# A change to a kernel

A Trainium2 kernel in raw Bass. Each change is traced through the code before it is run; then its result is given, and at the end why.

## The inputs

From the reference program:

~~~python
kernel_name = 'mk_prb_d2_jaxref_r8_3d2618'
~~~

The reference program's inputs, by name, type and shape:

~~~text
L0_attn_x: float32 [16, 512, 128]
L0_attn_wq_w: float32 [128, 128]
L0_attn_wk_w: float32 [128, 128]
L0_attn_wv_w: float32 [128, 128]
L0_attn_q_norm_w: float32 [128]
L0_attn_k_norm_w: float32 [128]
L0_attn_alpha_w: float32 [1, 8192]
L0_attn_theta_w: float32 [1, 8192]
L0_attn_eta_w: float32 [1, 8192]
L0_attn_mem_w0: float32 [256, 128]
L0_attn_mem_w1: float32 [128, 256]
L0_attn_mem_ln_w: float32 [128]
L0_ffn_conv_w: float32 [128, 128, 3]
L0_ffn_conv_b: float32 [128]
L0_ffn_wqkv: float32 [384, 128]
L0_ffn_bqkv: float32 [384]
L0_ffn_wo: float32 [128, 128]
L0_ffn_bo: float32 [128]
L0_ffn_ln1_g: float32 [128]
L0_ffn_ln1_b: float32 [128]
L0_ffn_gate_w: float32 [128, 8]
L0_ffn_gate_b: float32 [8]
L0_ffn_w1: float32 [8, 128, 512]
L0_ffn_b1: float32 [8, 512]
L0_ffn_w2: float32 [8, 512, 128]
L0_ffn_b2: float32 [8, 128]
L0_ffn_ln2_g: float32 [128]
L0_ffn_ln2_b: float32 [128]
L1_attn_Wqkv_w: float32 [384, 128]
L1_attn_Wqkv_b: float32 [384]
L1_attn_conv_w: float32 [128, 128, 3]
L1_attn_conv_b: float32 [128]
L1_attn_out_w: float32 [128, 128]
L1_attn_out_b: float32 [128]
L1_ffn_gate_weight: float32 [32, 128]
L1_ffn_gate_up_proj: float32 [32, 192, 128]
L1_ffn_down_proj: float32 [32, 128, 96]
~~~

## The kernel

This version passes the check below. Parts that the changes do not touch are left out, as marked.

~~~python
from contextlib import ExitStack
from dataclasses import dataclass
import concourse.bass as bass
from concourse import mybir
F32 = mybir.dt.float32
BF16 = mybir.dt.bfloat16
I32 = mybir.dt.int32
ACT = mybir.ActivationFunctionType
ALU = mybir.AluOpType
X = mybir.AxisListType.X
P = 128
D = 128
NB = 16
# ... lines 14 to 16 left out
N = NB * S
# ... lines 18 to 21 left out
H = 16
DH = 8
# ... lines 24 to 30 left out
CAP = 128
ROWS = N + CAP
HALF = P // 2
# ... lines 34 to 49 left out
PLACE = {name: (part, sum(w for _, w in columns[:n]), width)
         for part, columns in COLUMNS.items() for n, (name, width) in enumerate(columns)}
WIDTH = {part: sum(w for _, w in columns) for part, columns in COLUMNS.items()}
class Semaphores(ExitStack):
    def __init__(self):
        super().__init__()
        self.made = []
    def enter_context(self, semaphore):
        self.made.append(super().enter_context(semaphore))
        return self.made[-1]
    def clear(self, sp):
        for sem in self.made:
            sp.sem_clear(sem)
class Signal:
    def __init__(self, ctx, nc, name, per=1, first=0, unit=1):
        self.sem = ctx.enter_context(nc.semaphore(name))
# ... lines 66 to 68 left out
class Own:
    column = None
    def __init__(self, ctx, nc, name, engine, per, first=0):
        self.sem = ctx.enter_context(nc.semaphore(name))
# ... lines 73 to 75 left out
    def done(self, instruction):
        self.k += 1
        instruction.then_inc(self.sem, 1)
        self.engine.wait_ge(self.sem, self.i * self.per + (self.first + self.k))
# ... lines 80 to 85 left out
    for _ in range(3):
# ... lines 87 to 120 left out
class OwnSteps:
    def __init__(self, ctx, nc, name, engine):
        self.sem = ctx.enter_context(nc.semaphore(name))
        self.engine, self.k = engine, 0
    def done(self, instruction):
        self.k += 1
        instruction.then_inc(self.sem, 1)
        self.engine.wait_ge(self.sem, self.k)
    def hold(self, nc):
        nc.vector.memset(Own.column, 0.0)
def learn(nc, ctx0, K, ps, bank, x, xnt_d, mem, memw1t, consts, load_consts, load_layer0):
    with ExitStack() as ctx:
        def sb(name, shape, dt=F32):
            return ctx.enter_context(nc.sbuf_tensor("m_" + name, shape, dt))
# ... lines 135 to 143 left out
        xt = sb("xt", [P, CT * P])
# ... lines 145 to 189 left out
        x_loaded = [sig(f"x_loaded{i}", per=2, unit=16) for i in range(2)]
# ... lines 191 to 273 left out
        with nc.Block() as block:
            @block.sync
            def _(sp):
                def load(n):
                    for b in range(2):
                        sp.dma_start(xin[n % 2][b * CHUNK:(b + 1) * CHUNK, :, :],
                                     x.rearrange("(t b) s d -> b s t d", b=2)[b, n * CHUNK:(n + 1) * CHUNK, :, :]
                                     ).then_inc(x_loaded[n % 2].sem, 16)
                def store(n, h):
                    sp.wait_ge(xt_copied.sem, xt_copied.at(n, h + 1))
                    sp.dma_start(xnt_d.rearrange("(b d) s -> d b s", d=D)[:, h * CT:(h + 1) * CT, n * CHUNK:(n + 1) * CHUNK],
                                 xt[:, h * HW:(h + 1) * HW].rearrange("p (b s) -> p b s", s=CHUNK)).then_inc(xt_stored.sem, 16)
# ... lines 286 to 298 left out
            def _(pe):
# ... lines 300 to 464 left out
            def _(act):
# ... lines 466 to 474 left out
                def copy_xt(n, h):
# ... lines 476 to 479 left out
                    nc.scalar.activation(xt[:, h * HW:(h + 1) * HW], bank[4 + h], ACT.Copy).then_inc(xt_copied.sem, 1)
# ... lines 481 to 517 left out
                def gate_tanh(n):
# ... lines 519 to 522 left out
                    nc.scalar.activation(tg[:, CT:GATES], logits_ps(n)[:, CT:GATES], ACT.Tanh, scale=0.5 / NB).then_inc(tg_ready.sem, 1)
# ... lines 524 to 533 left out
                def less_two(s, h):
                    act.wait_ge(h_ready.sem, h_ready.at(s, h + 1))
                    nc.scalar.activation(dz[:, part(h), :], hid[:, part(h), :], ACT.Copy, bias=-2.0).then_inc(less_ready.sem, 1)
# ... lines 537 to 632 left out
            def _(pool):
# ... lines 634 to 695 left out
            def _(dve):
                own = OwnSteps(ctx0, nc, "m_own", dve)
                def sums(n):
                    dve.wait_ge(x_loaded[n % 2].sem, x_loaded[n % 2].at(n // 2, 2))
# ... lines 700 to 833 left out
class Ring:
    def __init__(self, ctx, nc, name, banks):
        self.ready = ctx.enter_context(nc.semaphore(name + "_ready"))
        self.free = ctx.enter_context(nc.semaphore(name + "_free"))
# ... lines 838 to 841 left out
    def bank(self, *job):
        return self.banks[self.index[job] % len(self.banks)]
    def count(self, *job):
        return self.index[job] + 1
    def room(self, *job):
        return max(0, self.index[job] + 1 - len(self.banks))
class Attention:
    def __init__(self, ctx, csem, nc, K, ps, bank, name, causal, turns, n_keys, side="left"):
        def sb(n, shape, dt=F32):
            return ctx.enter_context(nc.sbuf_tensor(f"{name}_{n}", shape, dt, side=side))
        def sig(n):
            return csem.enter_context(nc.semaphore(f"{name}_{n}"))
        self.nc, self.K, self.bank, self.causal, self.turns = nc, K, bank, causal, turns
        self.name, self.n_keys, self.ahead = name, n_keys, side == "right"
        self.m = Ring(csem, nc, name + "_m", [ps[:, 0:2, :], ps[:, 2:4, :]])
        self.s = Ring(csem, nc, name + "_s", [bank[4], bank[5], bank[6]])
        self.acc = bank[7]
        self.qk = sb("qk", [P, 2, S])
# ... lines 860 to 872 left out
        self.fresh = []
# ... lines 874 to 881 left out
        self.rows_cleared = sig("rows_cleared")
# ... lines 883 to 887 left out
    def late(self, ctx):
        def sb(n, shape, dt=F32):
            return ctx.enter_context(self.nc.sbuf_tensor(f"{self.name}_{n}", shape, dt))
        self.v += [sb(f"v{n}", [P, T, GAP + H * 32]) for n in range(1, self.n_keys)]
        self.maxima = [sb(f"maxima{n}", [P, groups * HG * T]) for n, groups in enumerate((EARLY, G - EARLY))]
        self.shift = [sb(f"shift{n}", [groups * HG * T, 2, P], BF16) for n, groups in enumerate((EARLY, G - EARLY))]
# ... lines 894 to 907 left out
    def cleared(self, p):
        return sum(turn <= p for turn, _, _ in self.fresh)
    def prepared(self, p):
        return sum((kind == "keys") + 1 if self.causal else 2 * (kind == "keys") for turn, kind, _ in self.fresh if turn == p)
    def together(self, s):
        return self.causal and s % T >= T // 2
# ... lines 914 to 926 left out
    def plan(self, more_m, more_s, turns):
        for p in turns:
            for s in range(SLOTS):
                if self.has(p):
                    for j in self.heads(s, 0):
                        self.s.add("exp", p, s, j)
                jobs = [("shift", *job) for job in self.moved(p, s)] + [("context", *job) for job in self.ended(p, s)] + more_m(p, s)
                maxima = [("max", p + 1, s, u) for u in self.units(s)] if self.has(p + 1) else []
                for job in maxima[0:1] + jobs + maxima[1:]:
                    self.m.add(*job)
                if s == WHOLE and self.has(p - 1):
                    self.s.add("whole", p - 1)
                for job in more_s(p, s):
                    self.s.add(*job)
                if self.has(p) and 1 in self.units(s):
                    for j in self.heads(s, 1):
                        self.s.add("exp", p, s, j)
    def pool_setup(self, pool):
        nc = self.nc
        nc.gpsimd.memset(self.one[:, :], 1.0).then_inc(self.tables_ready, 1)
        if self.causal:
            nc.gpsimd.memset(self.cover[:, :, :, :], 0.0).then_inc(self.covers_ready, 1)
            pool.wait_ge(self.covers_ready, 1)
            nc.gpsimd.memset(self.cover[:, 0, :, 0:HALF], 1.0)
            nc.gpsimd.memset(self.cover[:, 1, :, HALF:P], COVER).then_inc(self.covers_ready, 1)
            pool.wait_ge(self.covers_ready, 2)
            own_tile = self.K("tiles", 0, T)[0:P // PITCH, :].unsqueeze(2).broadcast_to([P // PITCH, T, P])
            shift_row = self.K("tiles", T, 1)[0:P // PITCH, :].unsqueeze(2).broadcast_to([P // PITCH, T, P])
            nc.gpsimd.tensor_tensor(self.covers[:, 1], self.cover[:, 1], own_tile, ALU.mult).then_inc(self.covers_ready, 1)
            nc.gpsimd.tensor_tensor(self.covers[:, 0], self.cover[:, 0], own_tile, ALU.mult).then_inc(self.covers_ready, 1)
            pool.wait_ge(self.covers_ready, 3)
            nc.gpsimd.tensor_tensor(self.covers[:, 1], self.covers[:, 1], shift_row, ALU.add).then_inc(self.covers_ready, 1)
# ... lines 959 to 963 left out
    def pool_value(self, pool, n):
        nc, v = self.nc, self.v[n]
# ... lines 966 to 974 stand in the diff
        part = [x[:, 0:n, :] for x in self.part]
# ... lines 976 to 983 stand in the diff
        pool.wait_ge(self.parted, 4 * p + 2)
        nc.gpsimd.tensor_copy(part[1], rest).then_inc(self.parted, 1)
        pool.wait_ge(self.parted, 4 * p + 3)
        nc.gpsimd.tensor_tensor(part[2], rest, part[1], ALU.subtract).then_inc(self.parted, 1)
    def sync_fresh(self, sp, p):
        for n, (turn, kind, x) in enumerate(self.fresh):
            if turn != p:
                continue
            sp.wait_ge(self.rows_cleared, n + 1)
            if self.causal:
                sp.wait_ge(self.covers_ready, 5)
                cover = self.covers[:, int(kind == "keys")].rearrange("r t p -> r (t p)")
                sp.dma_start(x[PARTS::PITCH, :, :], cover.unsqueeze(1).broadcast_to([P // PITCH, H // 2, S])).then_inc(self.fresh_loaded[p], 16)
            if kind == "keys":
                sp.wait_ge(self.tables_ready, 1)
                for w in range(int(self.causal), 2):
                    sp.dma_start(x[SHIFT + w::HALF, :, :], self.one[0:2, :].unsqueeze(1).broadcast_to([2, H // 2, S])
                                 ).then_inc(self.fresh_loaded[p], 16)
# ... lines 1002 to 1005 left out
    def sync_rows(self, sp, p):
        self.sync_fresh(sp, p)
        self.sync_parts(sp, p)
    def sync_parts(self, sp, p):
        sp.wait_ge(self.parted, 4 * p + 4)
        for r in range(PARTS):
            self.query_row(sp, p, r)
            if self.turns[p].first and (p or self.ahead):
                self.key_row(sp, p, r)
    def sync_shift(self, sp, p, n):
        groups = slice(0, 2 * EARLY) if n == 0 else slice(2 * EARLY, 2 * G)
        if p < BUFFERS and self.causal:
# ... lines 1018 to 1022 left out
    def tensor_maxima(self, pe, p, s, u):
        nc, (g, t) = self.nc, divmod(s, T)
        if s == 0 and u == 0:
# ... lines 1026 to 1028 left out
            if p == 0 and self.causal:
                pe.wait_ge(self.tables_ready, 2)
        if self.causal:
            t = T - 1 - t
        w = (t + 1) * P if self.causal else S
        out, qa, ka = self.m.bank("max", p, s, u), self.queries(p), self.keys(p)
        pe.wait_ge(self.m.free, self.m.room("max", p, s, u))
        for k in range(2) if self.together(s) else (0,):
            hh, k0 = 2 * g + u + k, k * w
            for half in range(2):
                rows = slice(half * HALF, half * HALF + SHIFT)
                last = nc.tensor.matmul(out[:, half, k0:k0 + w], qa[rows, hh, t * P:(t + 1) * P], ka[rows, hh, 0:w], start=True, stop=not self.causal)
            if self.causal:
                for n in range(2):
                    for half in range(2):
                        rows = slice(half * HALF, (half + 1) * HALF)
                        k1 = k0 + t * P + n * HALF
                        last = nc.tensor.matmul(out[:, half, k1:k1 + HALF], self.pick[n][rows, :], self.qmask[rows, :], start=False, stop=n == 1)
# ... lines 1047 to 1052 left out
    def tensor_scores(self, pe, p, s, u):
# ... lines 1054 to 1056 left out
        q0 = t * P if self.causal else 0
# ... lines 1058 to 1079 left out
    def tensor_values(self, pe, p, s):
        nc, (g, t) = self.nc, divmod(s, T)
        pe.wait_ge(self.s.free, self.s.count("exp", p, s, self.heads(s, self.units(s)[-1])[-1]))
        if s == 0:
            pe.wait_ge(self.m.free, self.m.count("v", self.turns[p].batch))
        pair, odd = divmod(g, 2)
        if t == 0 and odd == 0:
            pe.wait_ge(self.c_copied, p * PAIRS + pair)
        q0 = t * P if self.causal else 0
        for j in range(HG):
            column = GAP + (pair * 2 * HG + 2 * j + odd) * 32 - GAP * odd
            last = nc.tensor.matmul(self.acc[32 * j:32 * (j + 1), q0:S], self.values(p)[:, t, column:column + 32],
                                    self.prob[:, s % 2, j, q0:S], start=odd == 0 and t == 0, stop=odd == 1 and t == T - 1)
        last.then_inc(self.pv_ready, 1)
# ... lines 1094 to 1130 left out
    def scalar_exponentials(self, act, p, s, u):
        if u == 0 and p * SLOTS + s >= 2:
            act.wait_ge(self.pv_ready, p * SLOTS + s - 1)
        q0 = s % T * P if self.causal else 0
# ... lines 1135 to 1148 left out
    def scalar_rows(self, act):
        act.wait_ge(self.rows_cleared, self.cleared(0))
# ... lines 1151 to 1163 left out
                self.scalar_context(act, *job)
        if p == -2:
            self.scalar_rows(act)
# ... lines 1167 to 1175 stand in the diff
        dve.wait_ge(self.parted, 2)
# ... lines 1177 to 1183 stand in the diff
            t = T - 1 - t
        w = (t + 1) * P if self.causal else S
        if g < EARLY:
# ... lines 1187 to 1217 left out
    def vector_values(self, dve, batch, bias):
        src = self.m.bank("v", batch)[:, 0, :].rearrange("p (t h d) -> p t h d", t=T, d=DH)
        out = self.v[batch % len(self.v)][:, :, GAP:].rearrange("p t (h x) -> p t h x", x=32)[:, :, :, 0:DH]
        bias = bias.rearrange("p (h d) -> p h d", d=DH).unsqueeze(1).broadcast_to([P, T, H, DH])
        if batch < len(self.v):
            dve.wait_ge(self.values_cleared, 2 * (batch + 1))
        dve.wait_ge(self.m.ready, self.m.count("v", batch))
        self.nc.vector.tensor_tensor(out, src, bias, ALU.add).then_inc(self.m.free, 1)
# ... lines 1226 to 1241 left out
class Mix:
    def __init__(self, ctx, ctx0, nc):
        def sb(name, shape, dt=F32):
            return ctx.enter_context(nc.sbuf_tensor("a_" + name, shape, dt))
# ... lines 1246 to 1251 left out
        self.zero_ready = sig("zero_ready")
        self.zero_stored = sig("zero_stored", unit=16)
# ... lines 1254 to 1266 left out
        self.my_copied = sig("my_copied", first=-1)
# ... lines 1268 to 1284 left out
        self.xn2_ready = sig("xn2_ready")
# ... lines 1286 to 1295 left out
def attend0(nc, ctx0, K, ps, bank, a, x, mem, memw1t, consts_loaded, learned, xnt_d, xc_d, ctxt_d):
    with ExitStack() as ctx:
        def sb(name, shape, dt=F32):
            return ctx.enter_context(nc.sbuf_tensor("c_" + name, shape, dt))
        def sig(name):
            return ctx0.enter_context(nc.semaphore("c_" + name))
        xt = [sb(f"xt{n}", [P, S + 2]) for n in range(2)]
# ... lines 1303 to 1305 left out
        att = Attention(ctx, ctx0, nc, K, ps, bank, "c", False, turns, 3)
        att.late(ctx)
        CONVOLVE, QUERIES, KEYS, VALUES = (0, 2), 4, 5, 6
# ... lines 1309 to 1322 left out
        x_loaded = [sig(f"x_loaded{n}") for n in range(2)]
# ... lines 1324 to 1339 left out
        with nc.Block() as block:
            @block.sync
            def _(sp):
                def load_x(b):
                    sp.dma_start(xt[b % 2][:, 1:S + 1], xnt_d[b * P:(b + 1) * P, :]).then_inc(x_loaded[b % 2], 16)
                load_x(0)
                load_x(1)
                for p in range(-2, NB + 1):
# ... lines 1348 to 1361 left out
                    if p == LAST - 1:
# ... lines 1363 to 1365 left out
                        sp.wait_ge(xc_stored, 16 * NB)
# ... lines 1367 to 1370 left out
                sp.wait_ge(xc_stored, 16 * NB)
                sp.wait_ge(ctxt_stored, 16 * NB)
            @block.gpsimd
            def _(pool):
# ... lines 1375 to 1398 left out
            def _(pe):
                def extra(p, s):
# ... lines 1401 to 1403 left out
                    if s in CONVOLVE:
                        n = CONVOLVE.index(s)
                        out = att.s.bank("conv", b, n)[:, 0:S // 2]
                        if n == 0:
                            pe.wait_ge(x_loaded[b % 2], 16 * (b // 2 + 1))
# ... lines 1409 to 1429 left out
                def first_batch(job):
                    out = att.m.bank(job)
                    pe.wait_ge(att.m.free, att.m.room(job))
                    if job == "z":
# ... lines 1434 to 1437 left out
                        for t in range(T):
                            cols = slice(t * P, (t + 1) * P)
                            nc.tensor.matmul(tiled(out, 0)[:, t, :], ctxt0[:, cols], K("out0"), start=True, stop=False)
                            last = nc.tensor.matmul(tiled(out, 0)[:, t, :], xc0[:, cols], K("ident"), start=False, stop=True)
# ... lines 1442 to 1466 left out
                for p in range(-2, NB + 1):
                    att.tensor_turn(pe, p, extra, extra_m)
            @block.scalar
            def _(act):
                cols = K("cols0")
# ... lines 1472 to 1486 left out
                def extra(p, s):
# ... lines 1488 to 1491 left out
                    if s in CONVOLVE:
# ... lines 1493 to 1497 left out
                        nc.scalar.activation(xc[:, n * (S // 2):(n + 1) * (S // 2)], att.s.bank("conv", b, n)[:, 0:S // 2], ACT.Identity, bias=cols[:, 0:1]
                                             ).then_inc(att.s.free, 1)
                    if s == QUERIES:
# ... lines 1501 to 1503 left out
                        nc.scalar.activation(att.qk[:, 0, :], att.s.bank("q", b), ACT.Identity, bias=cols[:, 1:2]).then_inc(att.s.free, 1)
                    if s == KEYS:
                        act.wait_ge(att.s.ready, att.s.count("k", b))
                        nc.scalar.activation(att.qk[:, 1, :], att.s.bank("k", b), ACT.Identity, bias=cols[:, 2:3]).then_inc(att.s.free, 1)
                for p in range(-2, NB + 1):
                    att.scalar_turn(act, p, whole, extra)
            @block.vector
            def _(dve):
# ... lines 1512 to 1518 stand in the diff
                        first_batch(job_of(p, s))
                def first_batch(job):
                    out = att.m.bank(job)
                    q2 = a.q2[0]
                    if job == "z":
                        dve.wait_ge(att.parted, 4 * NB)
# ... lines 1525 to 1571 left out
                att.vector_clear(att.fresh[:att.cleared(0)])
                for p in range(-2, NB + 1):
                    att.vector_turn(dve, p, own, extra)
class Front:
    QUERIES, KEYS, VALUES = 0, 4, 8
    def __init__(self, ctx, csem, nc, K, ps, bank, xnt2_d):
        self.nc, self.K, self.xnt2_d = nc, K, xnt2_d
        self.xt = [ctx.enter_context(nc.sbuf_tensor(f"b_xt{n}", [P, S], F32, side="right")) for n in range(2)]
        self.x_loaded = [csem.enter_context(nc.semaphore(f"b_x_loaded{n}")) for n in range(2)]
        self.firsts, self.seconds = [Turn(b, True) for b in range(NB)], [Turn(b, False) for b in range(NB)]
        self.turns = self.firsts[0:2]
        for b in range(NB - 2):
# ... lines 1584 to 1620 stand in the diff
        def sb(name, shape, dt=F32):
            return ctx.enter_context(nc.sbuf_tensor("a_" + name, shape, dt))
        def tiled(b):
# ... lines 1624 to 1629 left out
        xt = sb("xt", [P, S])
# ... lines 1631 to 1633 left out
        zeros = sb("zeros", [P, D + E1])
# ... lines 1635 to 1658 left out
        zero_ready = a.zero_ready
        zero_stored = a.zero_stored
# ... lines 1661 to 1673 left out
        my_copied = a.my_copied
# ... lines 1675 to 1691 left out
        xn2_ready = a.xn2_ready
# ... lines 1693 to 1702 left out
        def made(engine, signal, m):
            engine.wait_ge(signal.sem, signal.at(m, signal.per))
        def is_last(m):
            return isinstance(m, int) and m == NB - 1
# ... lines 1707 to 1709 left out
        def steps(engine, ahead, experts, behind, looped=lambda i: None, after=lambda: None, early=lambda m: None, done=lambda: None):
            early(1)
            experts(0, 0, lambda e: ahead(1, 1, e))
            with engine.Fori(0, NB // 2 - 1) as i:
                looped(i)
                for n in (1, 0):
                    m = i * 2 + (2 - n)
                    def between(e):
                        behind(m - 1, 1 - n, e)
                        ahead(m + 1, 1 - n, e)
                    early(m + 1)
                    experts(m, n, between)
            after()
            experts(NB - 1, 1, lambda e: behind(NB - 2, 0, e))
            done()
            for e in range(E0):
                behind(NB - 1, 1, e)
# ... lines 1727 to 1732 stand in the diff
                    made_before(sp, z_ready, m)
                    sp.dma_start(xc[:, :], xc_d[bass.ds(m * P, P), :]).then_inc(context_loaded.sem, 16)
                    sp.dma_start(ctxt[:, :], ctxt_d[bass.ds(m * P, P), :]).then_inc(context_loaded.sem, 16)
                def ahead(m, n, e):
# ... lines 1737 to 1740 left out
                def behind(m, n, e):
                    if e == 0:
                        made(sp, sum_ready, m)
# ... lines 1744 to 1751 stand in the diff
                    if e == 2:
                        made(sp, xt2_ready, m)
                        sp.dma_start(xnt2_d[bass.ds(m * P, P), :], xt2[:, :]).then_inc(xt2_stored.sem, 16)
                    if e == 6:
                        made(sp, wts_ready, m)
                        sp.dma_start(table_d[bass.ds(m * S, S), D:D + E1].rearrange("(t p) d -> p t d", p=P), wts[:, :, :]
                                     ).then_inc(wts_stored.sem, 16)
# ... lines 1759 to 1771 stand in the diff
            @block.tensor
            def _(pe):
                def ahead(m, n, e):
                    if e == 1:
                        made(pe, xt_loaded, m)
                        made_before(pe, my_copied, m)
                        for t in range(T):
                            last = nc.tensor.matmul(tiled(1)[:, t, :], xt[:, t * P:(t + 1) * P], K("wq"), start=True, stop=True)
# ... lines 1780 to 1782 left out
                        for t in range(T):
                            cols = slice(t * P, (t + 1) * P)
                            nc.tensor.matmul(tiled(0)[:, t, :], ctxt[:, cols], K("out0"), start=True, stop=False)
                            last = nc.tensor.matmul(tiled(0)[:, t, :], xc[:, cols], K("ident"), start=False, stop=True)
# ... lines 1787 to 1814 left out
                def behind(m, n, e):
                    if e == 2:
                        made(pe, xn2_ready, m)
# ... lines 1818 to 1842 left out
                def experts(m, n, between):
                    up(m, n, 0)
                    for e in range(E0):
                        if e + 1 < E0:
# ... lines 1847 to 1856 stand in the diff
                def ahead(m, n, e):
                    if e == 1:
                        made(act, mq_ready, m)
                        made_before(act, sum_ready, m, 2)
                        nc.scalar.activation(q2[n][:, :, :], tiled(1), ACT.Tanh, scale=0.5).then_inc(mqt_ready.sem, 1)
                    if e == 3:
                        made(act, x1p_ready, m)
                        nc.scalar.activation(x1t[n][:, :], bank[0], ACT.Identity, bias=cols[:, 4:5], scale=cols[:, 3:4]).then_inc(x1t_ready.sem, 1)
# ... lines 1865 to 1872 left out
                    if e == 6:
                        made(act, my_ready, m)
                        nc.scalar.activation(yy[:, :, :], tiled(1), ACT.Copy).then_inc(my_copied.sem, 1)
                        made(act, my_copied, m)
                        nc.scalar.activation(sq[:, :, :], yy[:, :, :], ACT.Square).then_inc(my_squared.sem, 1)
                def behind(m, n, e):
# ... lines 1879 to 1885 left out
                def hidden(m, e):
                    if e >= 2 or not isinstance(m, int) or m:
                        act.wait_ge(down_ready.sem, down_ready.at(m, e - 1))
                    for f in range(FC):
                        u = e * FC + f
                        act.wait_ge(up_ready.sem, up_ready.at(m, u + 1))
                        nc.scalar.activation(hid[:, e % 2, f, :], bank[4 + u % 3], ACT.Relu, bias=K("upb0", u, 1)).then_inc(hid_ready.sem, 1)
                def experts(m, n, between):
                    hidden(m, 0)
                    for e in range(E0):
# ... lines 1896 to 1902 stand in the diff
                own = Own(ctx0, nc, "a_pool_own", pool, 2 * (2 * E0))
                def ahead(m, n, e):
                    if e == 1:
# ... lines 1906 to 1921 left out
                def behind(m, n, e):
                    pass
                def experts(m, n, between):
                    for e in range(E0):
                        between(e)
                def looped(i):
                    own.first, own.k, own.i = own.k, 0, i
# ... lines 1929 to 1936 stand in the diff
                own = Own(ctx0, nc, "a_own", dve, per)
                def ahead(m, n, e):
# ... lines 1939 to 1977 left out
                def behind(m, n, e):
# ... lines 1979 to 1984 left out
                    if e == 1:
                        made(dve, sum_ready, m)
                        made_before(dve, xn2_stored, m)
                        last = normalise(nc, own, xn2, acc[n], stats, mv, var[:, :], rstd[:, :], tmp[:, :], 1e-5)
# ... lines 1989 to 1995 stand in the diff
                        nc.vector.tensor_tensor(rl[:, :, :], lg, along(rmax[:, :], E1), ALU.subtract).then_inc(rl_ready.sem, 1)
                    if e == 6:
                        made(dve, rexp_ready, m)
# ... lines 1999 to 2014 left out
                def experts(m, n, between):
                    made(dve, acc_ready, m)
                    for e in range(E0):
                        dve.wait_ge(down_ready.sem, down_ready.at(m, e + 1))
                        for t in range(T):
                            last = nc.vector.scalar_tensor_tensor(acc[n][:, t, :], tiled(2 + e % 2)[:, t, :], gprob[n][:, t, e:e + 1], acc[n][:, t, :], ALU.mult, ALU.add)
# ... lines 2021 to 2032 stand in the diff
GROUPS = E1 // Q
class Routed:
    LOCAL, SELECT, ROWS, UP, GATE, HIDDEN, DOWN = 2, 4, 1, (5, 6), 7, 9, 11
    TOTAL, BEFORE, INCLUDED = 9, 10, 11
    def __init__(self, ctx, csem, nc, K, att, start, chosen, gate_up, down, table_d, sum_d):
        def sb(name, shape, dt=F32):
            return ctx.enter_context(nc.sbuf_tensor("r_" + name, shape, dt))
        def sig(name):
            return csem.enter_context(nc.semaphore("r_" + name))
        self.nc, self.K, self.att, self.start = nc, K, att, start
        self.gate_up, self.down, self.table_d, self.sum_d = gate_up, down, table_d, sum_d
# ... lines 2044 to 2050 left out
        self.count = sb("count", [NT, Q * P], BF16)
# ... lines 2052 to 2066 left out
        self.still = sb("still", [P, 2])
# ... lines 2068 to 2082 left out
    def jobs_s(self, p, s):
# ... lines 2084 to 2090 left out
        if h is not None:
            if s == self.ROWS:
# ... lines 2093 to 2100 left out
    def jobs_m(self, p, s):
        g = self.finding(p)
        return [("sel", g)] if g is not None and s == self.SELECT else []
    def tensor_s(self, pe, p, s):
        nc, ring = self.nc, self.att.s
        for job in self.jobs_s(p, s):
# ... lines 2107 to 2157 left out
    def scalar(self, act, p, s):
        nc, ring = self.nc, self.att.s
        for job in self.jobs_s(p, s):
            src = ring.bank(*job)
            act.wait_ge(ring.ready, ring.count(*job))
            if job[0] == "total":
                act.wait_ge(self.tables_ready, 1)
                last = nc.scalar.activation(self.total[0:NT, :], src[0:NT, 0:E1], ACT.Copy)
            if job[0] == "excl":
                last = nc.scalar.activation(self.excl[:, :], src[0:NT, 0:E1], ACT.Copy)
            if job[0] == "local":
                if job[1]:
                    act.wait_ge(self.att.m.ready, self.att.m.count("sel", job[1] - 1))
                last = nc.scalar.activation(self.count[:, :], src[0:NT, :], ACT.Copy)
            if job[0] == "rt":
                last = nc.scalar.activation(self.rt[:, :], src, ACT.Copy)
            if job[0] == "gu":
                both = src[:, 0:4 * F1].rearrange("p (q x) -> p q x", q=2)
                pair = slice(2 * job[2], 2 * job[2] + 2)
                nc.scalar.activation(self.th[:, pair, :], both[:, :, 0:F1], ACT.Tanh, scale=0.5)
                last = nc.scalar.activation(self.gu[:, pair, :], both, ACT.Copy)
            if job[0] == "ht":
                last = nc.scalar.activation(self.ht[:, :], src[0:F1, :], ACT.Copy, scale=0.5)
            if job[0] == "eo":
                g = job[1]
                if g >= 2:
                    act.wait_ge(self.added, 16 * Q * (g - 1))
                for q in range(Q):
                    last = nc.scalar.activation(self.out[g % 2][:, q, :], src[:, q * D:(q + 1) * D], ACT.Copy,
                                                scale=self.row[g % 2][:, q, D + g * Q + q:D + g * Q + q + 1])
            last.then_inc(ring.free, 1)
    def vector(self, dve, p, s, own):
        nc, s_ring, m_ring = self.nc, self.att.s, self.att.m
        if p == -1 and s == self.INCLUDED:
            dve.wait_ge(s_ring.free, s_ring.count("excl"))
            own.done(nc.vector.tensor_tensor(self.incl[:, :], self.excl[:, :], self.total[0:NT, :], ALU.add))
        g = self.finding(p)
        if g is not None and s == self.LOCAL:
            group = slice(g * Q, (g + 1) * Q)
            slots = self.K("slots")[0:NT, :].unsqueeze(1).broadcast_to([NT, Q, CAP])
            if g:
                dve.wait_ge(m_ring.ready, m_ring.count("sel", g - 1))
            nc.vector.tensor_tensor(self.passed[:, :, :], slots, self.incl[:, group].unsqueeze(2).broadcast_to([NT, Q, CAP]), ALU.is_ge)
            own.done(nc.vector.tensor_tensor(self.onehot[:, :, :], slots, self.excl[:, group].unsqueeze(2).broadcast_to([NT, Q, CAP]), ALU.is_ge))
            nc.vector.tensor_tensor(self.onehot[:, :, :], self.onehot[:, :, :], self.passed[:, :, :], ALU.subtract).then_inc(self.hot_ready, 1)
        if g is not None and s == self.SELECT:
            src = m_ring.bank("sel", g)
            dve.wait_ge(m_ring.ready, m_ring.count("sel", g))
            nc.vector.tensor_scalar(self.tiles[:, :], src[:, 1, 0:Q], float(P), None, ALU.mult)
            nc.vector.tensor_scalar(self.below[:, :, :], src[:, 0, :].rearrange("p (q k) -> p q k", q=Q), self.K("slot"), None, ALU.is_le
                                    ).then_inc(m_ring.free, 1)
            dve.wait_ge(m_ring.free, m_ring.count("sel", g))
            own.done(nc.vector.tensor_reduce(self.slot[:, :], self.below[:, :, :], X, ALU.add))
            own.done(nc.vector.tensor_tensor(self.slot[:, :], self.tiles[:, :], self.slot[:, :], ALU.add))
            nc.vector.tensor_scalar(self.index[:, g * Q:(g + 1) * Q], self.slot[:, :], self.K("spare"), None, ALU.min).then_inc(self.index_ready, 1)
        g = self.passing(p)
        if g is not None and s == self.GATE:
            dve.wait_ge(s_ring.free, s_ring.count("gu", g, 1))
            if g:
                dve.wait_ge(s_ring.ready, s_ring.count("ht", g - 1))
            own.done(nc.vector.scalar_tensor_tensor(self.th[:, :, :], self.th[:, :, :], 1.0, self.gu[:, :, 0:F1], ALU.add, ALU.mult))
            nc.vector.tensor_tensor(self.h[:, :, :], self.th[:, :, :], self.gu[:, :, F1:2 * F1], ALU.mult).then_inc(self.h_ready, 1)
# ... lines 2220 to 2222 left out
        nc.gpsimd.tensor_copy(self.earlier[:, :], self.K("before"))
# ... lines 2224 to 2271 left out
def layer1(nc, ctx0, K, front, chosen, gate_up, down, table_d, sum_d, result):
    with ExitStack() as ctx:
        def sb(name, shape, dt=F32):
            return ctx.enter_context(nc.sbuf_tensor("b_" + name, shape, dt))
        def sig(name):
            return ctx0.enter_context(nc.semaphore("b_" + name))
        xt, x_loaded, turns, firsts, seconds = front.xt, front.x_loaded, front.turns, front.firsts, front.seconds
        cpad = [sb(f"cpad{n}", [P, S + 2]) for n in range(2)]
        ctxt = sb("ctxt", [P, S])
        before = sb("before", [P, T, D])
# ... lines 2282 to 2284 left out
        att = front.att
        att.late(ctx)
        QUERIES, KEYS, VALUES, CONVOLVE, OUTPUT = Front.QUERIES, Front.KEYS, Front.VALUES, (4, 8), 5
# ... lines 2288 to 2328 left out
        with nc.Block() as block:
            @block.sync
            def _(sp):
# ... lines 2332 to 2362 left out
                sp.wait_ge(res_stored, 16 * NB)
            @block.gpsimd
            def _(pool):
# ... lines 2366 to 2389 left out
            def _(pe):
                def extra(p, s):
                    if s == QUERIES and first(p + 2):
                        b = turns[p + 2].batch
                        pe.wait_ge(x_loaded[b % 2], 16 * (b // 2 + 1))
                        pe.wait_ge(att.s.free, att.s.room("q", p + 2))
                        nc.tensor.matmul(att.s.bank("q", p + 2), K("q1"), xt[b % 2][:, :], start=True, stop=True).then_inc(att.s.ready, 1)
                    if s == KEYS and first(p + 2):
                        b = turns[p + 2].batch
                        pe.wait_ge(att.s.free, att.s.room("k", p + 2))
                        nc.tensor.matmul(att.s.bank("k", p + 2), K("k1"), xt[b % 2][:, :], start=True, stop=True).then_inc(att.s.ready, 1)
# ... lines 2401 to 2429 left out
            def _(act):
                cols = K("cols1")
# ... lines 2432 to 2442 left out
                def extra(p, s):
                    if s == QUERIES and first(p + 2):
                        act.wait_ge(att.s.ready, att.s.count("q", p + 2))
                        act.wait_ge(att.parted, 4 * (p + 2) - 2)
                        nc.scalar.activation(att.qk[:, 0, :], att.s.bank("q", p + 2), ACT.Identity, bias=cols[:, 0:1]).then_inc(att.s.free, 1)
                    if s == KEYS and first(p + 2):
                        act.wait_ge(att.s.ready, att.s.count("k", p + 2))
                        nc.scalar.activation(att.qk[:, 1, :], att.s.bank("k", p + 2), ACT.Identity, bias=cols[:, 1:2]).then_inc(att.s.free, 1)
# ... lines 2451 to 2461 left out
            def _(dve):
# ... lines 2463 to 2480 left out
def fused(nc, x, shared, memory, layer0_in, layer1_in, gate_up, down, result):
    given = {"shared": shared, "memory": memory, "layer0": layer0_in, "layer1": layer1_in}
    with ExitStack() as ctx:
        consts = {}
        loaded = ctx.enter_context(nc.semaphore("consts_loaded"))
        loaded0 = ctx.enter_context(nc.semaphore("consts0_loaded"))
        loaded1 = ctx.enter_context(nc.semaphore("consts1_loaded"))
        def hold(stack, part):
            consts[part] = stack.enter_context(nc.sbuf_tensor("consts_" + part, [P, WIDTH[part]], F32))
        def K(name, offset=0, width=None):
            part, start, w = PLACE[name]
            return consts[part][:, start + offset:start + offset + (w if width is None else width)]
# ... lines 2493 to 2501 left out
        bank = [psum[:, i, :] for i in range(8)]
# ... lines 2503 to 2505 left out
        xnt2_d = nc.dram_tensor("xnt2", [NB * P, S], F32, kind="Internal").ap()
        table_d = nc.dram_tensor("table", [ROWS, D + E1], F32, kind="Internal").ap()
        sum_d = nc.dram_tensor("sum", [ROWS, D], F32, kind="Internal").ap()
        with ExitStack() as first:
# ... lines 2510 to 2523 left out
            front = Front(ctx, ctx, nc, K, ps, bank, xnt2_d)
            mixture(nc, ctx, K, ps, bank, a, front, x, xnt_d, xc_d, ctxt_d, mem, memw1t, chosen, xnt2_d, table_d, sum_d)
        layer1(nc, ctx, K, front, chosen, gate_up, down, table_d, sum_d, result)
def pack(inputs):
# ... lines 2528 to 2530 left out
    def put(name, m, offset=0):
        part, start, _ = PLACE[name]
# ... lines 2533 to 2608 left out
~~~

## The check

Each version is built for the chip and then run in the instruction-level simulator with its race detector on. The run must end, and the outputs must be finite and agree with the reference within bounds. A version can fail by a data race, a semaphore race, a deadlock, NaN or inf, wrong values, a read of memory that it has not written, or a refusal by the build. The simulator fills memory that was never written with NaN and refuses most reads of bytes that still belong to an earlier tile. The race detector takes semaphore waits and drains, with what follows from them, as order. Queue order serves between TensorE's matmuls and transposes, except in the row-tile case below; on another engine it does not order a compute instruction's write after an earlier compute instruction's read, whatever the distance. It also counts as data races, when nothing orders them, two engines on one PSUM bank and 32-partition quadrant, reads included; two matmuls from different row tiles of one tiling mode into one bank and quadrant; and two Pool instructions in which different Q7 cores both read or both write the same 16 partitions, the cores being counted from each operand's start partition. A wait on an engine's compute instruction covers its earlier compute instructions. Most reads of SBUF or PSUM bytes last written under another tensor's name are refused, padding included.

## Change 1, to the kernel above

~~~diff
--- before.py
+++ after.py
@@ -966,9 +966,6 @@
         nc.gpsimd.memset(v[:, :, :], 0.0).then_inc(self.values_cleared, 1)
         pool.wait_ge(self.values_cleared, 2 * n + 1)
         nc.gpsimd.memset(v[:, :, GAP:].rearrange("p t (h x) -> p t h x", x=32)[:, :, :, DH:DH + 1], 1.0).then_inc(self.values_cleared, 1)
-    def pool_clear(self):
-        for _, _, x in self.fresh:
-            self.nc.gpsimd.memset(x[:, :, :], 0.0).then_inc(self.rows_cleared, 1)
     def pool_parts(self, pool, p, ready):
         nc, n = self.nc, 1 + self.turns[p].first
         qk, rest = self.qk[:, 0:n, :], self.rest[:, 0:n, :]
@@ -976,8 +973,6 @@
         pool.wait_ge(self.s.free, ready)
         if p:
             pool.wait_ge(self.rows_loaded, 16 * self.loads(p - 1))
-        elif self.causal:
-            pool.wait_ge(self.covers_ready, 5)
         nc.gpsimd.tensor_copy(part[0], qk).then_inc(self.parted, 1)
         pool.wait_ge(self.parted, 4 * p + 1)
         nc.gpsimd.tensor_tensor(rest, qk, part[0], ALU.subtract).then_inc(self.parted, 1)
@@ -1167,9 +1162,8 @@
     def vector_clear(self, buffers):
         for _, _, x in buffers:
             self.nc.vector.memset(x[:, :, :], 0.0).then_inc(self.rows_cleared, 1)
-    def vector_first(self, dve, ready):
-        nc = self.nc
-        dve.wait_ge(self.s.free, ready)
+    def vector_first(self):
+        nc, dve = self.nc, self.nc.vector
         nc.vector.tensor_copy(self.part[0][:, :, :], self.qk[:, :, :]).then_inc(self.parted, 1)
         dve.wait_ge(self.parted, 1)
         nc.vector.tensor_tensor(self.rest[:, :, :], self.qk[:, :, :], self.part[0][:, :, :], ALU.subtract).then_inc(self.parted, 1)
@@ -1177,7 +1171,6 @@
         nc.vector.tensor_copy(self.part[1][:, :, :], self.rest[:, :, :]).then_inc(self.parted, 1)
         dve.wait_ge(self.parted, 3)
         nc.vector.tensor_tensor(self.part[2][:, :, :], self.rest[:, :, :], self.part[1][:, :, :], ALU.subtract).then_inc(self.parted, 1)
-        self.vector_clear(self.fresh[self.cleared(0):])
     def vector_maxima(self, dve, p, s, u):
         g, t = divmod(s, T)
         if self.causal:
@@ -1512,7 +1505,9 @@
                 own = OwnSteps(ctx0, nc, "c_own", dve)
                 def extra(p, s):
                     if s == VALUES and p == -2:
-                        att.vector_first(dve, att.s.count("k", 0))
+                        dve.wait_ge(att.s.free, att.s.count("k", 0))
+                        att.vector_first()
+                        att.vector_clear(att.fresh[att.cleared(0):])
                     if s == VALUES and att.has(p + 2):
                         att.vector_values(dve, p + 2, K("vbias0"))
                     if job_of(p, s):
@@ -1584,37 +1579,37 @@
             self.turns += [self.firsts[b + 2], self.seconds[b]]
         self.turns += self.seconds[NB - 2:]
         self.att = Attention(ctx, csem, nc, K, ps, bank, "b", True, self.turns, 4, side="right")
-        jobs_m = {self.VALUES: [("v", 0)]}
-        jobs_s = {self.QUERIES: [("q", 0)], self.KEYS: [("k", 0)]}
-        self.att.plan(lambda p, s: jobs_m.get(s, []), lambda p, s: jobs_s.get(s, []), range(-2, -1))
+        self.att.plan(lambda p, s: [("v", 0)] if s == self.VALUES else [], lambda p, s: [], range(-2, -1))
+        self.projected = csem.enter_context(nc.semaphore("b_projected"))
+        self.copied = csem.enter_context(nc.semaphore("b_copied"))
     def load_x(self, sp, b):
         sp.dma_start(self.xt[b % 2][:, :], self.xnt2_d[b * P:(b + 1) * P, :]).then_inc(self.x_loaded[b % 2], 16)
     def pool_setup(self, pool):
         self.att.pool_setup(pool)
-        self.att.pool_clear()
-    def pool_parts(self, pool):
-        self.att.pool_parts(pool, 0, self.att.s.count("k", 0))
-    def sync_setup(self, sp):
+    def sync_loads(self, sp):
         self.load_x(sp, 0)
         self.load_x(sp, 1)
-        self.att.sync_fresh(sp, 0)
-    def sync_rows(self, sp):
-        self.att.sync_parts(sp, 0)
-    def tensor(self, pe):
+    def tensor_projection(self, pe):
+        nc, xt = self.nc, self.xt[0]
+        pe.wait_ge(self.x_loaded[0], 16)
+        for k, name in enumerate(("q1", "k1")):
+            nc.tensor.matmul(self.att.bank[k], self.K(name), xt[:, :], start=True, stop=True).then_inc(self.projected, 1)
+    def tensor_values(self, pe):
         nc, att, xt = self.nc, self.att, self.xt[0]
-        pe.wait_ge(self.x_loaded[0], 16)
-        nc.tensor.matmul(att.s.bank("q", 0), self.K("q1"), xt[:, :], start=True, stop=True).then_inc(att.s.ready, 1)
-        nc.tensor.matmul(att.s.bank("k", 0), self.K("k1"), xt[:, :], start=True, stop=True).then_inc(att.s.ready, 1)
+        pe.wait_ge(self.copied, 2)
         for t in range(T):
             last = nc.tensor.matmul(att.m.bank("v", 0)[:, 0, t * P:(t + 1) * P], xt[:, t * P:(t + 1) * P], self.K("v1"), start=True, stop=True)
         last.then_inc(att.m.ready, 1)
     def scalar(self, act):
         nc, att, cols = self.nc, self.att, self.K("cols1")
-        act.wait_ge(att.s.ready, att.s.count("q", 0))
-        nc.scalar.activation(att.qk[:, 0, :], att.s.bank("q", 0), ACT.Identity, bias=cols[:, 0:1]).then_inc(att.s.free, 1)
-        act.wait_ge(att.s.ready, att.s.count("k", 0))
-        nc.scalar.activation(att.qk[:, 1, :], att.s.bank("k", 0), ACT.Identity, bias=cols[:, 1:2]).then_inc(att.s.free, 1)
-    def vector(self, dve):
+        for k in range(2):
+            act.wait_ge(self.projected, k + 1)
+            nc.scalar.activation(att.qk[:, k, :], att.bank[k], ACT.Identity, bias=cols[:, k:k + 1]).then_inc(self.copied, 1)
+    def vector_parts(self, dve):
+        dve.wait_ge(self.att.covers_ready, 5)
+        dve.wait_ge(self.copied, 2)
+        self.att.vector_first()
+    def vector_values(self, dve):
         self.att.vector_values(dve, 0, self.K("vbias1"))
 def mixture(nc, ctx0, K, ps, bank, a, front, x, xnt_d, xc_d, ctxt_d, mem, memw1t, chosen, xnt2_d, table_d, sum_d):
     with ExitStack() as ctx:
@@ -1727,6 +1722,9 @@
         with nc.Block() as block:
             @block.sync
             def _(sp):
+                sp.wait_ge(zero_ready.sem, 1)
+                sp.dma_start(table_d[N:ROWS, :], zeros[:, :]).then_inc(zero_stored.sem, 16)
+                sp.dma_start(sum_d[N:ROWS, :], zeros[:, 0:D]).then_inc(zero_stored.sem, 16)
                 def early(m):
                     made_before(sp, mq_ready, m)
                     sp.dma_start(xt[:, :], xnt_d[bass.ds(m * P, P), :]).then_inc(xt_loaded.sem, 16)
@@ -1744,8 +1742,6 @@
                         sp.dma_start(sum_d[bass.ds(m * S, S), :].rearrange("(t p) d -> p t d", p=P), acc[n][:, :, :]
                                      ).then_inc(sum_stored.sem, 16)
                     if e == 1:
-                        if is_last(m):
-                            front.sync_rows(sp)
                         made(sp, xn2_ready, m)
                         sp.dma_start(table_d[bass.ds(m * S, S), 0:D].rearrange("(t p) d -> p t d", p=P), xn2[:, :, :]
                                      ).then_inc(xn2_stored.sem, 16)
@@ -1759,13 +1755,14 @@
                 def experts(m, n, between):
                     for e in range(E0):
                         between(e)
+                        if is_last(m) and e == 3:
+                            front.att.sync_fresh(sp, 0)
+                        if is_last(m) and e == 5:
+                            front.att.sync_parts(sp, 0)
                 def after():
                     made(sp, xt2_stored, NB - 3)
-                    front.sync_setup(sp)
+                    front.sync_loads(sp)
                 steps(sp, ahead, experts, behind, early=early, after=after)
-                sp.wait_ge(zero_ready.sem, 1)
-                sp.dma_start(table_d[N:ROWS, :], zeros[:, :]).then_inc(zero_stored.sem, 16)
-                sp.dma_start(sum_d[N:ROWS, :], zeros[:, 0:D]).then_inc(zero_stored.sem, 16)
                 sp.wait_ge(zero_stored.sem, 32)
                 for signal in (sum_stored, xn2_stored, xt2_stored, wts_stored):
                     sp.wait_ge(signal.sem, signal.at(NB, 0))
@@ -1847,10 +1844,10 @@
                             up(m, n, e + 1)
                         down(m, n, e)
                         between(e)
-                def done():
-                    made(pe, my_copied, NB - 1)
-                    front.tensor(pe)
-                steps(pe, ahead, experts, behind, done=done)
+                        if is_last(m) and e == 1:
+                            made(pe, my_copied, m)
+                            front.tensor_projection(pe)
+                steps(pe, ahead, experts, behind, done=lambda: front.tensor_values(pe))
             @block.scalar
             def _(act):
                 cols = K("cols0")
@@ -1896,7 +1893,9 @@
                         if e + 1 < E0:
                             hidden(m, e + 1)
                         between(e)
-                steps(act, ahead, experts, behind, done=lambda: front.scalar(act))
+                        if is_last(m) and e == 1:
+                            front.scalar(act)
+                steps(act, ahead, experts, behind)
             @block.gpsimd
             def _(pool):
                 nc.gpsimd.memset(zeros[:, :], 0.0).then_inc(zero_ready.sem, 1)
@@ -1929,8 +1928,9 @@
                 def after():
                     own.end()
                     own.k, own.i = 0, NB // 2 - 1
+                    made(pool, xn2_ready, NB - 2)
                     front.pool_setup(pool)
-                steps(pool, ahead, experts, behind, looped, after, done=lambda: front.pool_parts(pool))
+                steps(pool, ahead, experts, behind, looped, after)
             @block.vector
             def _(dve):
                 per = 2 * (2 + E0 + AHEAD_STEPS + BEHIND_STEPS) - 4
@@ -1989,7 +1989,7 @@
                         last.then_inc(xn2_ready.sem, 1)
                     if e == 4:
                         if is_last(m):
-                            front.vector(dve)
+                            front.vector_values(dve)
                         made(dve, route_ready, m)
                         lg = bank[7][:, 0:T * E1].rearrange("p (t e) -> p t e", t=T)
                         own.done(nc.vector.reduce_max(rmax[:, :], lg, X))
@@ -2021,12 +2021,17 @@
                         own.done(last)
                         nc.vector.sem_inc(down_used.sem, 1)
                         between(e)
+                        if is_last(m) and e in CLEARED:
+                            front.att.vector_clear(front.att.fresh[CLEARED[e]])
+                        if is_last(m) and e == 3:
+                            front.vector_parts(dve)
                 def looped(i):
                     own.first, own.k, own.i = own.k, 0, i
                 def after():
                     own.end()
                     own.k, own.i = 0, NB // 2 - 1
                 steps(dve, ahead, experts, behind, looped, after)
+CLEARED = {2: slice(0, 2), 4: slice(2, 4), 5: slice(4, 6), 6: slice(6, 7)}
 AHEAD_STEPS = NORMALISE_STEPS + 4 + RSQRT_STEPS + 2 + 2 + 4 + RSQRT_STEPS
 BEHIND_STEPS = 2 * NORMALISE_STEPS + 3 + 1 + 7
 Q = 4
~~~

### Trace

1. Hunks in order.
- `pool_clear` goes; `pool_parts` loses its `covers_ready` wait for p=0.
- `vector_first` drops its `s.free` wait and its trailing clear; attend0 now writes both itself.
- `Front` takes jobs q0 and k0 out of `s` ring, adds `b_projected` and `b_copied`, and projects into banks 0 and 1. The split into `part` moves from Pool to DVE.
- SP: the zero stores move to the block's start; `sync_fresh(0)` follows e=3 and `sync_parts(0)` follows e=5 of the last batch.
- PE: projection after e=1, values in `done`. ACT: copies after e=1.
- Pool: `made(pool, xn2_ready, NB - 2)` before setup, and no parts.
- DVE: `CLEARED` memsets after e=2,4,5,6, and `vector_parts` after e=3.

2. Is attend0 altered? Its DVE still waits for `att.s.count("k", 0)`, then does the four steps, then clears `fresh[cleared(0):]`. The order equals the old body. In `vector_first`, `dve` becomes `self.nc.vector`, which has `wait_ge`. The waits 1, 2, 3 on `parted` still separate each read from its producer. Closed.

3. Ring counts. Formerly q0 and k0 had indices 0 and 1 of `s`, with two increments each of `ready` and `free`. The plan entries, both matmul increments and both activation increments leave together. The next added job therefore has index 0 and count 1, and the semaphore also stands at 0. Layer1's printed `extra` uses `p + 2`; its plan starts after the front's `range(-2, -1)`, so the next such turn is 1. Nothing printed looks up q0 or k0 afterwards. The `m` entry v0 remains at index 0, bank 0.

4. Do the new waits of the last batch form a cycle? `steps` runs `after()`, then `experts(15, 1, behind(14, 0, e))`.
- SP in `after` waits for `xt2_stored` of batch 13, stored during `experts(14)`, then loads x 0 and 1. Those DRAM rows belong to batches 0 and 1, covered by that wait.
- PE does up(0), up(1), down(0), between(0), up(2), down(1), between(1), then waits for `my_copied` of 15 and `x_loaded[0]` at 16. The former was produced in `ahead(15)` during `experts(14)`; the latter was issued before SP entered this pass.
- ACT does hidden(0), hidden(1), between(0), hidden(2), between(1), then waits `projected` 1 and 2. Hidden(2) asks for `down_ready.at(15, 1)`, which down(0) supplies before the projection. PE's up(2), issued before the projection, may need ACT to drain earlier hidden banks; hidden(0), hidden(1) and the start of hidden(2) precede `front.scalar` on ACT. No ring arises.
- Pool waits for `xn2_ready` of 14, which DVE increments inside between(1). Setup then gives `covers_ready` 5 through Pool's own waits; its lines 959 to 963 are left out.
- DVE after e=3 waits for covers 5 and `copied` 2, both fed by the above without needing DVE past e=3. PE's down(2) and down(3) and ACT's hidden blocks come after work that is already enabled.
- SP after e=3 waits for `rows_cleared`, covers and tables; after e=5 it waits `parted` 4, all supplied by DVE up to e=3 and by Pool. DVE needs no SP store between those points in the printed lines.
No cycle is found.

5. `rows_cleared`. `sync_fresh(0)` asks for n+1 for the entries of turn 0. DVE has given 2 after e=2. Are these enough? The list's construction is left out. The slices 2, 2, 2, 1 total seven and agree with four key buffers and three query buffers taken in turn order, so turn 0 has entries 0 and 1. DVE then proceeds to e=4 without SP, so even a later entry would only delay SP. The slices cover each index 0 to 6 once. E0 exceeds 6, since existing code has work at e=6 inside `behind`.

6. Fresh rows: memset by DVE, then DMA by SP. SP's wait on `rows_cleared` orders the turn 0 buffers before the broadcasts, and `sync_parts` follows on the same waiting queue. Its part rows come after `parted` 4. Later buffers retain SP's `n + 1` wait inside `sync_fresh`. Closed for these accesses.

7. `part`, `rest` and `qk`. ACT writes `qk[:, 0]` and `qk[:, 1]`, incrementing `copied` to 1 and 2; DVE waits 2. The removed `covers_ready` wait suggests that the cover scratch shares space with the parts; `vector_parts` supplies the same value 5 before its first write, and that wait covers Pool's earlier instructions. Four increments of `parted` by DVE replace four by Pool. Pool's turn 1 starts in a later block and waits `rows_loaded` of turn 0. SP issues those loads only after `parted` 4, so the increments of the two engines are ordered. ACT's later overwrite of `qk` waits for `4 * 1 - 2 = 2`, after both reads of it. Closed.

8. PSUM bank 1. Its users in `ahead` include mq (read by tanh) and my (read by the copy to `yy`). PE waits `my_copied` for 15, and no `ahead` follows for batch 16. K is then projected there and read by ACT. The next writer in layer1 is a block later.

9. PSUM bank 0. Z and x1p are among its users; ACT reads x1p at e=3 of `ahead`, before my at e=6, so `my_copied` covers that ACT read. A DVE read of z precedes x1p on the chain z, x1, x1p, though its wait is left out. Could `behind(14)` use bank 0 or 1 between e=2 and e=7 while ACT reads the projection? Lines 1818 to 1842 are left out; the printed logits are in bank 7. In the earlier code v0 stayed in bank 0 from `done` until DVE's e=4 of `behind(15)`, across PE's transposes at e=2, so those cannot be in bank 0. For bank 1 the mq guard of `ahead` at e=1 names only `my_copied`. No conflict appears in the printed lines.

10. Values. PE waits `copied` 2 before writing v0 into bank 0, so ACT's read of q there has finished. Matmul output is 512 columns in pieces of 128, one bank. DVE's `vector_values` waits `m.ready` and `values_cleared` 2 before reading. ACT reading a bank into SBUF with a per-partition bias `cols[:, k:k + 1]` is legal, and `cols1` columns 0 and 1 are those formerly used.

11. Zero stores. Pool's first instruction increments `zero_ready`; SP waits 1, then stores 128 rows to `table_d` and `sum_d`. The final wait of 32 stays. The other stores go to rows below N, so nothing overlaps. Earlier issue does not block: Pool's memset comes before its loop.

12. Own counters. The new DVE memsets and parts use `rows_cleared` and `parted`, not `own.done`, so `own.k` and `per` are unchanged. `is_last` is false for a loop register, so the additions stay out of the loop body. `CLEARED` is a module name resolved at the call. Two semaphores are added; the total cannot be formed here.

13. Weighing. The riskiest new access is the projection into banks 0 and 1 amid the last batch's experts. `made(pe, my_copied, m)` guards its entry, and `pe.wait_ge(self.copied, 2)` guards the reuse by v0. The remaining doubt is in the omitted bank users. No printed line fails, so a pass is forecast.

Verdict before the run: it passes the check (chance of passing: 79 in 100).

### Result

The version passed the check. It also gave the right result on a Trainium2 chip.

## Why change 1 passed

A near version deadlocked:

~~~text
DeadlockException: Deadlock detected!
simulate(): machine quiescent with 17 timeline(s) still parked — deadlock:
  core 0 I-14178: parked on SemWait { wait: SyncWait { sync_type: semaphore, id: 248, ant_name: Some("b_parted"), wait_mode: sem_ge_imm, wait_value: Some(4), wait_reg: None }, receive_overhead_ns: 0 }
  core 0 I-17661: parked on SemWait { wait: SyncWait { sync_type: semaphore, id: 210, ant_name: Some("a_wts_stored"), wait_mode: sem_ge_imm, wait_value: Some(240), wait_reg: None }, receive_overhead_ns: 7 }
[cut]
~~~

From that version to this one:

~~~diff
--- before.py
+++ after.py
@@ -2024,6 +2024,6 @@
                         if is_last(m) and e in CLEARED:
                             front.att.vector_clear(front.att.fresh[CLEARED[e]])
-                            if e == 3:
-                                front.vector_parts(dve)
+                        if is_last(m) and e == 3:
+                            front.vector_parts(dve)
                 def looped(i):
                     own.first, own.k, own.i = own.k, 0, i
~~~

It could most easily have broken where the split into parts moves from Pool to DVE. SP's `sync_parts(0)`, called after `e == 5` of the last batch, begins with `sp.wait_ge(self.parted, 4 * p + 4)`, which is 4. All four increments now come from `vector_first`, reached for this `Attention` only through `front.vector_parts(dve)`; the call in `attend0` is on another object with its own `parted`. Here the call stands under its own `if is_last(m) and e == 3:`, so the four increments are emitted, and in the printed lines the SP work that they rest on, such as the loads of `front.sync_loads(sp)`, is issued before SP reaches that wait.

In the near version the call sits under `e in CLEARED`. The keys of `CLEARED` are 2, 4, 5 and 6, so the nested `e == 3` is never true and the four increments do not exist. The message agrees: `b_parted` is parked at 4. SP is then stuck before `between(6)`, where `behind(14, 0, 6)` would issue batch 14's `wts` store. The parked wait for `a_wts_stored` at 240, which is 15 stores of 16, is likely the wait for that store before `wts` is used for batch 15; the waiting line is not printed.

The rule comes from the code and the message: a wait must have increments that are really emitted.

The trace in hindsight. The forecast was right. Step 4 decided it, with step 7: DVE after e=3 supplies `parted` 4 for SP's wait, and no ring arises. The recount agrees: `parted` 4, `4 * 1 - 2 = 2`, and slices 2 + 2 + 2 + 1 = 7.

Step 5 guessed the make-up of `fresh`, step 7 guessed that the cover scratch shares space with the parts, and step 9 inferred about unseen bank users; steps 4 and 8 lean on left-out lines too. The pass settles for the simulator the doubts over the omitted bank users and over `rows_cleared`. The chip run is reported to give the right result.

To carry over. When a producer moves into a loop under a condition on the index, check that the enclosing conditions can all hold at that index, here 3 against the keys of `CLEARED`. Then match the emitted increments to the wait on the other engine.
